# A change to a kernel

A Trainium2 kernel in raw Bass. Each change is traced through the code before it is run; then its result is given, and at the end why.

## The inputs

From the reference program:

~~~python
kernel_name = 'mk_macaron_d2_jaxref_r8_2ab22f'
~~~

The reference program's inputs, by name, type and shape:

~~~text
L0_attn_x: float32 [8, 512, 128]
L0_attn_norm_in_g: float32 [128]
L0_attn_norm_in_b: float32 [128]
L0_attn_Wqkv: float32 [6, 384, 128]
L0_attn_bqkv: float32 [6, 384]
L0_attn_Wo: float32 [6, 128, 128]
L0_attn_bo: float32 [6, 128]
L0_attn_ln1_g: float32 [6, 128]
L0_attn_ln1_b: float32 [6, 128]
L0_attn_ln2_g: float32 [6, 128]
L0_attn_ln2_b: float32 [6, 128]
L0_attn_W1: float32 [6, 512, 128]
L0_attn_b1: float32 [6, 512]
L0_attn_W2: float32 [6, 128, 512]
L0_attn_b2: float32 [6, 128]
L0_ffn_gate_w: float32 [128, 8]
L0_ffn_w1: float32 [8, 128, 512]
L0_ffn_b1: float32 [8, 512]
L0_ffn_w2: float32 [8, 512, 128]
L0_ffn_b2: float32 [8, 128]
L1_attn_Wq: float32 [128, 128]
L1_attn_Wk: float32 [128, 128]
L1_attn_Wv: float32 [128, 128]
L1_attn_Wf1: float32 [128, 8]
L1_attn_Wf2: float32 [8, 128]
L1_attn_Wg: float32 [128, 16]
L1_attn_Wo1: float32 [128, 8]
L1_attn_Wo2: float32 [8, 128]
L1_attn_ln_w: float32 [128]
L1_attn_Wout: float32 [128, 128]
L1_ffn_ln1_g: float32 [128]
L1_ffn_ln1_b: float32 [128]
L1_ffn_ln2_g: float32 [128]
L1_ffn_ln2_b: float32 [128]
L1_ffn_Wq: float32 [128, 128]
L1_ffn_bq: float32 [128]
L1_ffn_Wk: float32 [128, 128]
L1_ffn_bk: float32 [128]
L1_ffn_Wv: float32 [128, 128]
L1_ffn_bv: float32 [128]
L1_ffn_Wo: float32 [128, 128]
L1_ffn_bo: float32 [128]
L1_ffn_Wr: float32 [128, 8]
L1_ffn_br: float32 [8]
L1_ffn_e_w1: float32 [8, 128, 512]
L1_ffn_e_b1: float32 [8, 512]
L1_ffn_e_w2: float32 [8, 512, 128]
L1_ffn_e_b2: float32 [8, 128]
~~~

## The kernel

This version passes the check below. Parts that the changes do not touch are left out, as marked.

~~~python
from contextlib import ExitStack
import numpy as np
import concourse.bass as bass
from concourse import mybir
F32 = mybir.dt.float32
BF16 = mybir.dt.bfloat16
I32 = mybir.dt.int32
U32 = mybir.dt.uint32
ALU = mybir.AluOpType
ACT = mybir.ActivationFunctionType
AX_X = mybir.AxisListType.X
P = 128
BATCHES, TOKENS = 8, 512
TPB = TOKENS // P
TILES = BATCHES * TPB
HEADS, HD = 16, 8
LAYERS = 6
HID = 512
CHUNKS = HID // P
EXPERTS = 8
PAST = 125
# ... lines 22 to 27 left out
SLOT = 16
# ... lines 29 to 32 left out
class Tally:
    def __init__(self):
        self.base, self.n = 0, 0
    def value(self):
        return self.base + self.n
# ... lines 38 to 40 left out
        self.eng, self.sem = eng, sem
    def add(self, ins):
        ins.then_inc(self.sem, 1)
        self.n += 1
    def join(self):
        self.eng.wait_ge(self.sem, self.value())
    def link(self, ins):
        self.add(ins)
        self.join()
# ... lines 50 to 110 left out
class LayerPipeline:
    STAGES, UNITS, ITEMS, LEAD, LAG, SLOTS = LAYERS * BATCHES, 2 * LAYERS * BATCHES, TPB, 5, 2, 3
    D_BANKS, A_BANKS, SUMS = (0, 1, 2, 3), (4, 5, 7), 6
    def __init__(self, sem):
# ... lines 115 to 129 left out
        self.number(("D", "prep", 0))
        for use in self.first_projections():
            self.number(use)
        for m in range(self.LEAD):
            for g in range(4):
                self.number(("D", "S", m, g))
        self.number(("D", "max0", 0))
        for u in range(self.UNITS + 5):
            for i in range(self.ITEMS):
                for half in range(2):
                    for use in self.bracket(u, i, half) + self.shared(u, i, half):
                        self.number(use)
            if u % 2:
                for use in self.feed_forward(u // 2):
                    self.number(use)
# ... lines 145 to 149 left out
    def number(self, use):
        ring = self.D if use[0] == "D" else self.A
# ... lines 152 to 192 left out
        return m if 0 <= m < self.ITEMS * self.UNITS else None
class ExpertPhase:
    GROUPS, FIRST_SCALED = BATCHES, 2
    def __init__(self, sem, tag):
        self.c_ready = sem(tag + "c_ready")
        self.T_done = sem(tag + "T_done")
        self.T_ev = sem(tag + "T_ev")
        self.up_done = sem(tag + "up_done")
        self.gelu_done = sem(tag + "gelu_done")
        self.y_done = sem(tag + "y_done")
        self.acc_done = sem(tag + "acc_done")
        self.add_done = sem(tag + "add_done")
    def tile(self, use, g, i):
        return TPB * g + i if use else TPB * (TPB * (g % 2) + i) + g // 2
    def step(self, use):
        return 1 if use else TPB
    def group(self, use, g):
        return self.GROUPS * use + g
    def scaled(self, use, g):
        return use == 0 and g >= self.FIRST_SCALED
    def addition(self, g, e):
        return (g - self.FIRST_SCALED) * EXPERTS + e
    def result(self, use, g, e):
        return self.group(use, g) * EXPERTS + e
SLOTS = TILES + EXPERTS
class RoutedPhase:
    RING = 8
    GROUPS = SLOTS // TPB
    MOVES = GROUPS // 2
    CONSTANTS = 10
    MARKS = 4
    def __init__(self, sem):
        self.consts = sem("s_consts")
        self.one_hot = sem("s_one_hot")
        self.counted = sem("s_counted")
        self.routed = sem("s_routed")
        self.rows_out = sem("s_rows_out")
        self.marked = sem("s_marked")
        self.summed = sem("s_summed")
        self.inverted = sem("s_inverted")
        self.biased = sem("s_biased")
        self.x_in = [sem(f"s_x_in{g}") for g in range(self.GROUPS)]
        self.w_in = [sem(f"s_w_in{k}") for k in range(self.RING)]
        self.T_done = sem("s_T_done")
        self.T_ev = sem("s_T_ev")
        self.up_done = sem("s_up_done")
# ... lines 239 to 245 stand in the diff
    def group(self, use, g):
        return self.GROUPS * use + g
    def weights_in(self, use, j):
        return 32 * ((SLOTS // self.RING) * use + j // self.RING + 1)
class Entry:
    PAIRS = BATCHES // 2
    def __init__(self, sem):
        self.var_ready = sem("in_var_ready")
        self.rstd_ready = sem("in_rstd_ready")
        self.ready = sem("in_rows_ready")
    def roots(self, use, b):
        return self.PAIRS * use + b // 2 + 1
    def rows(self, use, b):
        return BATCHES * use + b + 1
class RecurrencePhase:
    GROUPS, CHUNK, BANKS, BY_ACT = BATCHES, P, (4, 6), ("rows", "small", "f", "gate")
    QUERIES = TOKENS - SEEN
    def __init__(self, sem):
        self.var_ready = sem("r_var_ready")
        self.rstd_ready = sem("r_rstd_ready")
        self.h_ready = sem("r_h_ready")
        self.p_done = sem("r_p_done")
        self.pa_ev = sem("r_pa_ev")
        self.st_ready = sem("r_st_ready")
        self.sg_ready = sem("r_sg_ready")
        self.st_out = sem("r_st_out")
# ... lines 272 to 284 left out
        self.cleared = sem("r_cleared")
# ... lines 286 to 292 left out
        self.use, self.consumed, counts = {}, [], [0, 0]
# ... lines 294 to 313 left out
def build(nc, d, out):
    ctx = ExitStack()
    with ctx:
        def sb(name, shape, dt=F32):
            return ctx.enter_context(nc.sbuf_tensor(name, shape, dt))
        def sem(name):
            return ctx.enter_context(nc.semaphore(name))
# ... lines 321 to 357 left out
        zero = sb("zero", [P, P])
        ones = sb("ones", [P, P])
        rt = [sb(f"rt{i}", [P, TILES, EXPERTS]) for i in range(4)]
        C = sb("C", [P, TILES, EXPERTS])
# ... lines 362 to 373 left out
        def take(*shape):
            n = int(np.prod(shape))
            v = arena[:, at[0]:at[0] + n]
            at[0] += n
            assert at[0] <= 34048
            if len(shape) == 2:
                v = v.rearrange("p (a b) -> p a b", b=shape[1])
            if len(shape) == 3:
                v = v.rearrange("p (a b c) -> p a b c", b=shape[1], c=shape[2])
            return v
        A = take(TILES, P)
        H = take(TILES, P)
# ... lines 386 to 408 left out
        junk_at = at[0]
        junk = take(4, 512)
        at[0] = TILES * P
        aws, arows, fw1s, fw2s, frows, wqks = ([aw[:], take(4, P)], [arow[:], take(4, P)], [fw1[:], take(HID)],
                                               [fw2[:], take(CHUNKS, P)], [frow[:], take(3, P)], [wqk, take(4, P)])
        hids = hid + [take(512) for _ in range(2)]
        assert at[0] <= 2 * TILES * P
        at[0] = rows_at
        PTs = PT + [take(4 * 512)]
        at[0] = spare
        junk0 = take(8, KPAD + P)
        nbos, nb2s = ([sb(f"{n}{q}", [P, 1]) for q in range(2)] for n in ("nbo", "nb2"))
        at[0] = 2 * TILES * P
        XS = take(SLOTS, P)
        owner = take(SLOTS)
        b1s = take(SLOTS, CHUNKS)
        expert_of = take(SLOTS).bitcast(I32)
        assert at[0] <= 2 * TILES * P + 2 * 2 * 2 * TOKENS + 2 * 2 * (KPAD + TOKENS)
        Y = w1.rearrange("p e (t k) -> p (e t) k", k=P)
        slot_of = C[:, 0:TPB, :].rearrange("p a b -> p (a b)").bitcast(U32)
        in_tile = A
        part = [at_PT + 4 * 512 * q for q in range(3)]
        at[0] = part[0]
        up_to = take(TILES, SLOTS)
        before = take(P)
        along = take(EXPERTS, TILES)
        full = take(TILES)
        place = take(P)
        above, low = take(TILES), take(TILES)
        token_of = take(SLOTS).bitcast(U32)
        assert at[0] <= part[1]
        at[0] = part[1]
        slots, edges, number = take(SLOTS), take(SLOTS), take(TILES)
        lane = take(8)
        tiles_of, ends, starts = take(EXPERTS), take(EXPERTS), take(EXPERTS)
        owned = take(SLOTS)
        hits = take(SLOTS, EXPERTS)
        biased = take(SLOTS * CHUNKS, EXPERTS)
        where = take(TILES)
        total = take(SLOTS)
        assert at[0] <= part[2]
        CH = RecurrencePhase.CHUNK
        at[0] = 0
        HT = take(TILES * P)
        KW = [take(CH, 2, HD) for _ in range(2)]
        assert at[0] == 2 * TILES * P
        HR = [z.rearrange("p (i k) -> p i k", k=P) for z in zT]
        at[0] = 2 * TILES * P
        UA = [take(CH, 2, HD) for _ in range(2)][::-1]
        KD, FD, VD = (take(HD, CH) for _ in range(3))
        QD = {2: take(HD, 3 * CH - (TOKENS - SEEN)), 3: take(HD, CH)}
        KT = take(CH, HD)
        FT, VT = ([take(CH, HD) for _ in range(2)] for _ in range(2))
        stk, stv, stq, stf = (take(TOKENS) for _ in range(4))
        KV = take(2, HD, HD)
        FS = take(HD, HD)
        MJ = take(HD * HD, 3)
        SH = take(STEP_RING, HD, HD)
        M1 = take(2 * HD, HD)
        XY = take(2, HD)
        OQ = take(STEP_RING, HD, HD)
        GATE = take(BATCHES, OUT)
        assert at[0] <= rows_at - 2 * TPB * P - 2 * 512
        at[0] = rows_at
        zR, small = take(TOKENS), take(TOKENS)
        shift = zR[:, 0:P]
        at[0] = junk_at
        OD = take(HD, SEEN)
        scaled = [take(TOKENS) for _ in range(2)]
        N2, RN, T1 = (frow[:, k, :] for k in range(3))
        C1 = fw1[:, 32:32 + CH]
        G1 = [fw2[:, 2 + q, :] for q in range(2)]
        at[0] = 0
        OF = take(BATCHES, SEEN)
        at[0] = 2 * TILES * P + 2 * CH * HD
        EX = take(BATCHES, TOKENS)
        assert at[0] <= 2 * TILES * P + 4 * CH * HD + 3 * HD * CH
        chunks = TOKENS // CH
        scr_k = nc.dram_tensor("scr_k", [chunks, BATCHES, P, CH], F32, kind="Internal").ap()
        scr_v = nc.dram_tensor("scr_v", [chunks, BATCHES, P, CH], F32, kind="Internal").ap()
# ... lines 489 to 496 stand in the diff
        phase = sem("phase")
        const_ready = sem("const_ready")
        sink = sem("sink")
        v_chain = sem("v_chain")
        g_chain = sem("g_chain")
        a_chain = sem("a_chain")
        var_ready = sem("var_ready")
        rstd_ready = sem("rstd_ready")
        L = LayerPipeline(sem)
        cau = AttentionPhase(sem, "c_", H)
        moe = ExpertPhase(sem, "m_")
        attn_out = sem("attn_out")
        ffn_out = sem("ffn_out")
        h_ready = sem("h_ready")
        pT_done = sem("pT_done")
        pT_ev = sem("pT_ev")
        lg_done = sem("lg_done")
        d_ready = sem("d_ready")
        e_ready = sem("e_ready")
        yb_done = sem("yb_done")
        yb_ev = sem("yb_ev")
        S1 = RoutedPhase(sem)
        E = Entry(sem)
        R = RecurrencePhase(sem)
        ENGINES = 5
        def gate(eng):
# ... lines 523 to 533 left out
        CONSTANTS = 29
# ... lines 535 to 540 left out
        def tiles(arr, b):
            return arr[:, bass.ts(b, TPB), :]
# ... lines 543 to 546 left out
        def _(sp):
# ... lines 548 to 558 left out
            def load_ffn(layer):
                q = layer % 2
                load(fw1s[q], d["ffn_w1"][layer])
                load(fw2s[q], d["ffn_w2"][layer])
                load(frows[q], d["ffn_row"][layer].partition_broadcast(P))
                load(fcols[q][:], d["ffn_col"][layer])
                load(b2cs[q][:], d["ffn_row"][layer][0].rearrange("(p a) -> p a", a=1))
            def load_router(a):
                load(eb2[:], d[a + "_b2"])
                load(gate_w[:], d[a + "_gate"])
            def load_first_biases(a):
                with nc.allow_non_contiguous_dma(reason="small bias columns"):
                    load(eb1[:], d[a + "_b1"].rearrange("e (c f) -> f e c", f=P))
            def load_experts(a):
                load(w1[:], d[a + "_w1"].rearrange("e d f -> d e f"))
                load(w2[:], d[a + "_w2"].rearrange("e (c f) d -> f e c d", f=P))
                load_first_biases(a)
            load(X[:], d["x"].rearrange("b (i p) f -> p (b i) f", p=P))
            load_router("L0")
            load_first_biases("L0")
            load(crow[:], d["crow"].partition_broadcast(P))
            load(pos[:], d["pos"].rearrange("(i p) f -> p i f", p=P))
            load(rev[:], d["rev"].partition_broadcast(P))
            load(brow[:], d["L1_br"].partition_broadcast(P))
            sp.wait_ge(loaded, n[0])
            barrier(sp, PH_SETUP)
# ... lines 585 to 594 stand in the diff
            barrier(sp, PH_MOE1)
            def routed_experts(use):
                def weights(j):
                    k = j % S1.RING
                    if j >= S1.RING:
                        sp.wait_ge(S1.down_done, S1.tile(use, j - S1.RING) + 1)
                    e = sp.value_load(expert_of[0:1, j:j + 1], min_val=0, max_val=EXPERTS - 1)
                    sp.dma_start(w1[:, k, :].unsqueeze(1),
                                 d["L0_w1"][bass.ds(e, 1)].rearrange("e d f -> d e f")).then_inc(S1.w_in[k], 16)
# ... lines 604 to 621 stand in the diff
                    sp.wait_ge(attn_out, (l - 1) * BATCHES)
                load_attention(l)
                sp.wait_ge(loaded, n[0])
                if l < LAYERS:
                    assert n[0] == attention_loaded(l)
                    if l >= 2:
                        sp.wait_ge(ffn_out, (l - 1) * BATCHES)
                    load_ffn(l)
                    sp.wait_ge(loaded, n[0])
                    assert n[0] == ffn_loaded(l)
            barrier(sp, PH_LAYERS)
            rows_out(1)
            barrier(sp, PH_MOE2)
            routed_experts(1)
            sp.wait_ge(E.var_ready, 2 * BATCHES)
            load_router("L1")
            load_experts("L1")
            load(pos[:], d["rec_w"])
            load(fw1[:, 0:8], d["rec_f1"])
            load(fw1[:, 8:16], d["rec_o1"])
            load(fw1[:, 16:32], d["rec_g"])
            load(fw2[0:8, 0, :], d["rec_f2"])
            load(fw2[64:72, 1, :], d["rec_o2"])
            load(fcol[:, 0:1], d["rec_lnw"].rearrange("(p a) -> p a", a=1))
            assert n[0] == LAST_LOADED
            def group_out(g):
# ... lines 648 to 688 left out
        def _(pool):
# ... lines 690 to 700 left out
            def constant_marks(n):
# ... lines 702 to 705 left out
                for r in range(2):
                    m = Perm[:, r, :, 0:HD]
                    pool.affine_select(out=m, in_=m, compare_op=ALU.not_equal, fill=1.0, base=-64 * r,
                                       pattern=[[-HD, 8], [-1, HD]], channel_multiplier=1).then_inc(const_ready, 1)
# ... lines 710 to 713 left out
            pool.memset(zero[:], 0.0).then_inc(const_ready, 1)
# ... lines 715 to 719 left out
            pool.affine_select(out=ident[:], in_=ident[:], compare_op=ALU.not_equal, fill=1.0, base=0,
                               pattern=[[-1, P]], channel_multiplier=1).then_inc(const_ready, 1)
            for m in (mask_win[:, P:], mask_win0[:, KPAD:], mask_cau[:, TOKENS - P:]):
                pool.affine_select(out=m, in_=m, compare_op=ALU.is_ge, fill=BIG, base=0,
                                   pattern=[[-1, P]], channel_multiplier=1).then_inc(const_ready, 1)
            pool.memset(mask_win0[:, 0:1], BIG).then_inc(const_ready, 1)
            m = mask_win0[:, 1:2]
            pool.affine_select(out=m, in_=m, compare_op=ALU.is_ge, fill=BIG, base=PAST - 1,
                               pattern=[[0, 1]], channel_multiplier=-1).then_inc(const_ready, 1)
            pool.affine_select(out=slot8[:], in_=slot8[:], compare_op=ALU.not_equal, fill=1.0, base=-HD,
                               pattern=[[-SLOT, 8]], channel_multiplier=1).then_inc(const_ready, 1)
            pool.affine_select(out=slotm[:], in_=slotm[:], compare_op=ALU.is_ge, fill=0.0, base=0,
                               pattern=[[-SLOT, 8]], channel_multiplier=1).then_inc(const_ready, 1)
            pool.wait_ge(const_ready, 26)
            pool.affine_select(out=slotm[:], in_=slotm[:], compare_op=ALU.is_ge, fill=0.0, base=HD - 1,
                               pattern=[[SLOT, 8]], channel_multiplier=-1).then_inc(const_ready, 1)
            pool.affine_select(out=mask_win[:], in_=mask_win[:], compare_op=ALU.is_ge, fill=BIG, base=PAST - P,
                               pattern=[[1, 2 * P]], channel_multiplier=-1).then_inc(const_ready, 1)
            m = mask_win0[:, KPAD:]
            pool.affine_select(out=m, in_=m, compare_op=ALU.is_ge, fill=BIG, base=PAST,
                               pattern=[[1, P]], channel_multiplier=-1).then_inc(const_ready, 1)
            pool.wait_ge(const_ready, CONSTANTS)
# ... lines 742 to 765 left out
            def layers():
                def select(m):
                    t = L.turned[m % L.ITEMS]
                    view = PTs[m % L.SLOTS][:, 0:8 * t.w].rearrange("p (h q) -> p h q", q=t.w)
                    pool.wait_ge(L.a_ev, L.A["T", m, 3] + 1)
                    a = view[:, :, 0:P]
                    pool.affine_select(out=a, in_=a, compare_op=ALU.is_ge, fill=0.0, base=0,
                                       pattern=[[0, 8], [1, P]], channel_multiplier=-1).then_inc(L.mask_done, 1)
                    pool.wait_ge(L.mask_done, 2 * m + 1)
                    a = view[:, :, PAST + 1:t.w]
                    pool.affine_select(out=a, in_=a, compare_op=ALU.is_ge, fill=0.0, base=-1,
                                       pattern=[[0, 8], [-1, t.w - PAST - 1]], channel_multiplier=1)\
                        .then_inc(L.mask_done, 1)
                def root(kind, s):
                    at = TPB * (s % BATCHES)
                    n = L.norm[kind, s]
# ... lines 782 to 786 left out
                def affine(kind, s):
                    l, b = divmod(s, BATCHES)
                    x = A[:, TPB * b:TPB * (b + 1), :]
                    rows, g = (arows[l % 2], 2) if kind == 1 else (frows[l % 2], 1)
                    pool.wait_ge(L.applied, L.norm[kind, s] + 1)
                    pool.wait_ge(L.rows_ready, 2 * l + 1 if kind == 1 else min(2 * l + 2, 2 * LAYERS - 1))
                    chain.link(pool.tensor_tensor(x, x, row(rows[:, g, :]), ALU.mult))
                    pool.tensor_tensor(x, x, row(rows[:, g + 1, :]), ALU.add)\
                        .then_inc(attn_out if kind == 1 else ffn_out, 1)
                for s in range(L.STAGES + 3):
                    for r in range(2):
                        kind, b = (1, s - 2) if r == 0 else (2, s - 3)
                        normed = 0 <= b < L.STAGES
                        if normed:
                            root(kind, b)
                        for i in range(L.ITEMS):
                            if s < L.STAGES:
                                select(L.ITEMS * (2 * s + r) + i)
                            if i == 1 and normed:
                                affine(kind, b)
                            enter(0, s, r, i)
            def attention(S, u0):
                def select(b, r, i):
                    n = S.item(u0, b, r, i)
                    t = S.turned[i]
                    heads = 4 * len(t.vs)
                    view = PT[i % 2][:, 0:heads * t.w].rearrange("p (h q) -> p h q", q=t.w)
                    pool.wait_ge(S.exp_done, 4 * n + 4 + EXP_START)
                    m = view[:, :, 0:P]
                    pool.affine_select(out=m, in_=m, compare_op=ALU.is_ge, fill=0.0, base=0,
                                       pattern=[[0, heads], [1, P]], channel_multiplier=-1)\
                        .then_inc(S.mask_done, 1)
                for b in range(BATCHES):
                    for r in range(2):
                        for i in range(S.items):
                            select(b, r, i)
                            if (r, i) == ROOT_AT and b:
                                rsqrt(TPB)
                            enter(u0 // BATCHES + 1, b, r, i)
                rsqrt(TPB)
            def routing_constants(use):
                n = S1.CONSTANTS * use
                pool.memset(before, 1.0).then_inc(S1.consts, 1)
                pool.memset(along, 1.0).then_inc(S1.consts, 1)
                pool.iota(full, pattern=[[P, TILES]], base=0, channel_multiplier=0,
                          allow_small_or_imprecise_dtypes=True).then_inc(S1.consts, 1)
                pool.iota(slots, pattern=[[1, SLOTS]], base=0, channel_multiplier=0,
                          allow_small_or_imprecise_dtypes=True).then_inc(S1.consts, 1)
                pool.iota(lane, pattern=[[0, 8]], base=0, channel_multiplier=1,
                          allow_small_or_imprecise_dtypes=True).then_inc(S1.consts, 1)
                pool.iota(edges, pattern=[[P, SLOTS]], base=0, channel_multiplier=0,
# ... lines 838 to 844 stand in the diff
                                   pattern=[[1, P]], channel_multiplier=-1).then_inc(S1.consts, 1)
                pool.memset(along[:, :, 0:1], 0.0).then_inc(S1.consts, 1)
# ... lines 847 to 868 stand in the diff
                pool.wait_ge(E.var_ready, BATCHES * use + b + count)
                chain.link(newton_rows(n, at))
                chain.link(pool.tensor_tensor(t, once, once, ALU.mult))
                chain.link(pool.tensor_tensor(t, t, mv[:, at:at + n, 1], ALU.mult))
                chain.link(pool.tensor_scalar(nv[:, 0:n], t, EPS, None, ALU.add))
                chain.link(root_of(n, twice))
                pool.tensor_tensor(twice, twice, once, ALU.mult).then_inc(E.rstd_ready, 1)
            def enter(use, b, r, i):
                if b >= E.PAIRS - 1:
# ... lines 878 to 885 stand in the diff
            pool.sem_inc(cau.exp_done, EXP_START)
            pool.sem_inc(cau.pv_done, PV_START)
            for s in (moe.T_done, moe.T_ev, moe.gelu_done, moe.acc_done):
                pool.sem_inc(s, START)
            pool.sem_inc(yb_ev, START)
            barrier(pool, PH_SETUP)
            routing_constants(0)
            rsqrt(TILES)
            barrier(pool, PH_MOE1)
            routed_experts(0)
            layers()
            barrier(pool, PH_LAYERS)
            routing_constants(1)
            rsqrt(TILES)
            barrier(pool, PH_MOE2)
            routed_experts(1)
            def recurrent_experts():
                def root(g):
                    nb = r1[:, TPB * g:TPB * (g + 1)]
                    pool.wait_ge(R.var_ready, g + 1)
                    chain.link(newton_rows(TPB, TPB * g))
                    chain.link(pool.tensor_tensor(nb, mv[:, TPB * g:TPB * (g + 1), 0], rstd[:, TPB * g:TPB * (g + 1)],
                                                  ALU.mult))
                    pool.tensor_scalar(nb, nb, -1.0, None, ALU.mult).then_inc(R.rstd_ready, 1)
                for c in range(R.GROUPS // 2):
                    root(2 * c)
# ... lines 912 to 920 left out
                pool.memset(EX, 0.0).then_inc(R.cleared, 1)
# ... lines 922 to 932 left out
            constant_marks(CONSTANTS + 6)
            pool.wait_ge(const_ready, CONSTANTS + 10)
# ... lines 935 to 938 left out
        def _(pe):
# ... lines 940 to 943 left out
            def layers():
# ... lines 945 to 965 left out
                def rows_turned(n):
# ... lines 967 to 969 left out
                    else:
                        pe.wait_ge(E.ready, E.rows(0, n))
# ... lines 972 to 1075 left out
                def values(m):
# ... lines 1077 to 1085 left out
                    for v in range(2):
                        for k, g in enumerate(T_ORDER):
                            at = 32 * (8 * r + 2 * g + v) - SLOT * v
                            x = pe.matmul(ps[32 * g:32 * g + 32, L.SUMS, t.q0:t.q0 + t.w], Vx[p][:, t.block, at:at + 32],
                                          PTs[m % L.SLOTS][:, (2 * k + v) * t.w:(2 * k + v + 1) * t.w],
# ... lines 1091 to 1144 left out
            def attention(S, u0, m0):
# ... lines 1146 to 1155 left out
                def rows_turned(b, use):
                    bank7(use)
                    pe.wait_ge(E.ready, E.rows(u0 // BATCHES + 1, b))
                    turn_rows(7, H[:, TPB * b:TPB * (b + 1), :], S.shared_done)
# ... lines 1160 to 1309 left out
            def expert_pre(v0):
# ... lines 1311 to 1321 left out
                for b in range(BATCHES):
# ... lines 1323 to 1325 left out
                    turn_rows(5 + 2 * (b % 2), H[:, TPB * b:TPB * (b + 1), :], pT_done)
# ... lines 1327 to 1330 left out
                if use < 2:
                    pe.wait_ge(S1.one_hot, use + 1)
                    pe.wait_ge(S1.consts, S1.CONSTANTS * (use + 1))
# ... lines 1334 to 1337 left out
                    for t in range(TILES):
                        if t % (TILES // S1.MARKS) == 0:
                            pe.wait_ge(S1.marked, S1.MARKS * use + t // (TILES // S1.MARKS) + 1)
                        m = pe.matmul(ps[:, 3, 0:SLOTS], in_tile[:, t, :], up_to[:, t, :], start=(t == 0),
                                      stop=(t == TILES - 1), skip_group_check=True)
                    m.then_inc(S1.summed, 1)
            def routed_experts(use):
                def turn(g):
                    n = S1.group(use, g)
# ... lines 1347 to 1349 left out
                    turn_rows(5 + g % 2, XS[:, TPB * g:TPB * (g + 1), :], S1.T_done)
                def up(j):
                    n, g = S1.tile(use, j), j // TPB
                    pe.wait_ge(S1.T_ev, S1.group(use, g) + 1)
# ... lines 1354 to 1361 left out
                def down(j):
                    n, g, i = S1.tile(use, j), j // TPB, j % TPB
                    if i == 0 and S1.group(use, g) >= 2:
                        pe.wait_ge(S1.y_ev, S1.group(use, g) - 1)
# ... lines 1366 to 1376 left out
                for j in range(SLOTS):
                    if j + 1 < SLOTS:
# ... lines 1379 to 1383 left out
            pe.wait_ge(const_ready, CONSTANTS)
# ... lines 1385 to 1393 left out
            def dense(use):
                S = moe
                order = [(e, c) for e in range(EXPERTS) for c in range(CHUNKS)]
                def turn(g):
                    pe.wait_ge(S.T_ev, S.group(use, g) + START)
# ... lines 1399 to 1402 left out
                def biases(g):
                    pe.wait_ge(S.T_ev, S.group(use, g) + 1 + START)
                    pe.wait_ge(yb_ev, S.group(use, g) + START)
# ... lines 1406 to 1411 left out
                def add(g, e):
                    pe.wait_ge(S.acc_done, S.result(use, g, e) + 2 + START)
                    m = pe.matmul(ps[:, 7, :], ident[:], scaled[e % 2], start=False, stop=e == EXPERTS - 1,
                                  skip_group_check=True)
                    m.then_inc(S.add_done, 1)
                    if e == EXPERTS - 1:
                        pe.wait_ge(S.add_done, S.addition(g, e) + 1)
                        pe.sem_inc(yb_done, 1)
# ... lines 1420 to 1531 left out
        def _(act):
# ... lines 1533 to 1535 left out
            def layers():
# ... lines 1537 to 1550 left out
                def keys(n, r):
                    bank = written("k", n, r)
                    k, bias = K[n % 2][r], colks[n // BATCHES % 2][:, r:r + 1]
                    if n % BATCHES < 2:
                        act.activation(k[:, 0:KPAD], zero[:, 0:KPAD], ACT.Identity, bias=bias)
# ... lines 1556 to 1571 left out
                def probs(m, k):
                    w = 2 * L.turned[m % L.ITEMS].w
                    bank = written("T", m, k)
                    if k == 0 and m >= L.SLOTS:
                        act.wait_ge(L.pv_done, m - L.SLOTS + 1)
                    act.activation(PTs[m % L.SLOTS][:, k * w:(k + 1) * w], bank[:, 0:w], exp, scale=-1.0)\
# ... lines 1578 to 1586 left out
                def apply(kind, s):
                    act.wait_ge(L.rstd_ready, L.norm[kind, s] + 1)
# ... lines 1589 to 1615 left out
                for u in range(L.UNITS + 6):
                    s, r = divmod(u, 2)
                    for i in range(L.ITEMS):
                        for half in range(2):
# ... lines 1620 to 1627 left out
                            if (i, half) == (1, 0):
                                kind, b = (1, s - 2) if r == 0 else (2, s - 3)
                                if 0 <= b < L.STAGES:
                                    apply(kind, b)
# ... lines 1632 to 1715 left out
            def routed_experts(use):
                def turned(g):
                    n = S1.group(use, g)
# ... lines 1719 to 1734 left out
                for j in range(SLOTS):
# ... lines 1736 to 1748 left out
            def dense(use):
                S = moe
                def turn(g):
                    act.wait_ge(S.T_done, S.group(use, g) + 1 + START)
                    act.activation(cT[g % 2][0:EXPERTS, :], ps[0:EXPERTS, 5, :], copy).then_inc(S.T_ev, 1)
                def scale(g, e):
# ... lines 1755 to 1758 left out
                    for i in range(TPB):
                        m = act.activation(scaled[e % 2][:, i * P:(i + 1) * P], ps[:, 2 + e % 2, i * P:(i + 1) * P],
                                           ACT.Identity, bias=zero[:, 0:1],
# ... lines 1762 to 1836 left out
            for b in range(2, BATCHES):
                act.wait_ge(R.y_done, b + 1)
                for i in range(TPB):
                    t = TPB * b + i
                    m = act.activation(A[:, t, :], ps[:, 4 + b % 4, i * P:(i + 1) * P], ACT.Identity,
                                       bias=zero[:, 0:1], scale=rstd[:, t:t + 1])
# ... lines 1843 to 1847 left out
        def _(dve):
# ... lines 1849 to 1876 left out
            def layers():
# ... lines 1878 to 1932 left out
                def stats(kind, s, *use):
# ... lines 1934 to 1982 left out
            def attention(S, u0, m0):
                def written(use):
                    dve.wait_ge(S.shared_done, use + 1)
                def weights():
                    if u0:
                        dve.wait_ge(const_ready, CONSTANTS + 10)
# ... lines 1989 to 1997 left out
                def project_out(b, use):
                    x = tiles(A, b)
# ... lines 2000 to 2030 left out
                def post_share(b):
                    chain.link(dve.scalar_tensor_tensor(out=tiles(X, b), in0=tiles(A, b), scalar=0.5,
                                                        in1=tiles(X, b), op0=ALU.mult, op1=ALU.add))
                def post_stats(b):
                    norm_stats(lambda t: A[:, b * TPB + t, :], TPB)
                def post_apply(b):
                    norm_wait()
                    norm_apply(lambda t: H[:, b * TPB + t, :], lambda t: A[:, b * TPB + t, :], TPB)
                def post_gain(b):
                    x = tiles(H, b)
                    chain.link(dve.tensor_tensor(x, x, row(crow[:, 2, :]), ALU.mult))
                def post_bias(b):
                    post_share(b)
                    x = tiles(H, b)
# ... lines 2045 to 2081 left out
                    stage(b, b % 2, b == 0, b == BATCHES - 1)
                b = BATCHES - 1
                sums_turned(1, 1, shared_use("od_1", m0, b, after=True))
                project_out(b, shared_use("wo", m0, b, after=True))
                for step in posts.values():
                    step(b)
            def route(use):
                by_expert = lambda a: a.rearrange("p (t e) -> p e t", e=EXPERTS)
                flat = lambda a: a.rearrange("p a b -> p (a b)")
                dve.wait_ge(S1.consts, S1.CONSTANTS * (use + 1))
                dve.wait_ge(S1.counted, use + 1)
                dve.wait_ge(S1.one_hot, use + 1)
                count = rt[0][:].rearrange("p t e -> p (t e)").rearrange("p (e t) -> p e t", t=TILES)
                upto = rt[1][:].rearrange("p t e -> p (t e)").rearrange("p (e t) -> p e t", t=TILES)
                full_tiles = rt[2][:].rearrange("p t e -> p (t e)").rearrange("p (e t) -> p e t", t=TILES)
                chosen = rt[3][:].rearrange("p t e -> p e t")
                chain.link(dve.tensor_scalar(count, by_expert(ps[:, 2, 0:TILES * EXPERTS]), float(P), None, ALU.mult))
                chain.link(dve.tensor_tensor_scan(flat(upto), flat(along), flat(count), 0.0, ALU.mult, ALU.add))
                chain.link(dve.tensor_tensor(full_tiles, upto[:, :, TILES - 1:].broadcast_to([P, EXPERTS, TILES]),
                                             full.unsqueeze(1).broadcast_to([P, EXPERTS, TILES]), ALU.is_gt))
                chain.link(dve.tensor_reduce(tiles_of, full_tiles, AX_X, ALU.add))
                chain.link(dve.tensor_tensor_scan(ends, along[:, 0, 1:1 + EXPERTS], tiles_of, 0.0, ALU.mult, ALU.add))
                chain.link(dve.tensor_tensor(starts, ends, tiles_of, ALU.subtract))
                chain.link(dve.tensor_scalar(starts, starts, float(P), None, ALU.mult))
                chain.link(dve.tensor_tensor(upto, upto, count, ALU.subtract))
                chain.link(dve.tensor_tensor(upto, upto, by_expert(ps[:, 1, 0:TILES * EXPERTS]), ALU.add))
                chain.link(dve.tensor_tensor(upto, upto, starts.unsqueeze(2).broadcast_to([P, EXPERTS, TILES]),
# ... lines 2109 to 2115 stand in the diff
                chain.link(dve.tensor_reduce(above, up_to, AX_X, ALU.add))
                chain.add(dve.tensor_tensor(up_to, up_to, number.unsqueeze(2).broadcast_to(by_tile), ALU.mult))
                chain.link(dve.scalar_tensor_tensor(out=low, in0=above, scalar=-float(P), in1=where, op0=ALU.mult,
                                                    op1=ALU.add))
                n = TILES // S1.MARKS
                for k in range(S1.MARKS):
                    of = slice(n * k, n * (k + 1))
                    dve.tensor_tensor(in_tile[:, of], place.unsqueeze(1).broadcast_to([P, n, P]),
                                      low[:, of].unsqueeze(2).broadcast_to([P, n, P]), ALU.is_equal)\
                        .then_inc(S1.marked, 1)
                over = [P, SLOTS, EXPERTS]
                chain.link(dve.tensor_tensor(hits, slots.unsqueeze(2).broadcast_to(over),
                                             ends.unsqueeze(1).broadcast_to(over), ALU.is_ge))
                chain.link(dve.tensor_reduce(owned, hits, AX_X, ALU.add))
                chain.link(dve.tensor_scalar(owned, owned, float(EXPERTS - 1), None, ALU.min))
                dve.tensor_copy(expert_of[:], owned).then_inc(S1.routed, 1)
                dve.wait_ge(S1.summed, use + 1)
                chain.link(dve.tensor_copy(total, ps[:, 3, 0:SLOTS]))
                chain.link(dve.tensor_tensor(total[:, 0:SLOTS - 1], total[:, 0:SLOTS - 1], total[:, 1:], ALU.subtract))
                dve.tensor_copy(token_of[:], total).then_inc(S1.inverted, 1)
            def tile_biases(use):
                over = [P, SLOTS, EXPERTS]
                chain.link(dve.tensor_scalar(owner, owned, lane[:, 0:1], None, ALU.is_equal))
                chain.link(dve.tensor_tensor(hits, owned.unsqueeze(2).broadcast_to(over),
                                             slots[:, 0:EXPERTS].unsqueeze(1).broadcast_to(over), ALU.is_equal))
                for c in range(CHUNKS):
                    one = biased[:, SLOTS * c:SLOTS * (c + 1), :]
                    chain.link(dve.tensor_tensor(one, hits, eb1[:, :, c].unsqueeze(1).broadcast_to(over), ALU.mult))
                    m = dve.tensor_reduce(b1s[:, :, c], one, AX_X, ALU.add)
                    if c < CHUNKS - 1:
                        chain.link(m)
                m.then_inc(S1.biased, 1)
            def routed_experts(use):
                tile_biases(use)
                for g in range(S1.GROUPS):
                    dve.wait_ge(S1.down_done, S1.tile(use, TPB * (g + 1)))
                    dve.tensor_copy(XS[:, TPB * g:TPB * (g + 1), :],
                                    ps[:, 3 + g % 2, :].rearrange("p (i k) -> p i k", k=P)).then_inc(S1.y_ev, 1)
# ... lines 2154 to 2160 stand in the diff
                chain.join()
                entry_stats(b)
            def centred(b):
                if b < 2:
                    dve.wait_ge(R.x_done, b + 1)
                else:
                    dve.wait_ge(R.z_ev, b - 1)
                    chain.link(dve.tensor_tensor(tiles(X, b), tiles(A, b), tiles(X, b), ALU.add))
                for t in range(TPB * b, TPB * (b + 1)):
                    chain.add(dve.scalar_tensor_tensor(out=X[:, t, :], in0=shift, scalar=r1[:, t:t + 1],
                                                       in1=X[:, t, :], op0=ALU.mult, op1=ALU.add))
                chain.join()
                entry_stats(b)
            def scaled(dst, b, by):
                for t in range(TPB * b, TPB * (b + 1)):
                    chain.add(dve.tensor_scalar(dst[:, t, :], X[:, t, :], mv[:, t, 0:1], by[:, t:t + 1],
                                                ALU.subtract, ALU.mult))
            def normed(use, b):
                dve.wait_ge(E.rstd_ready, E.roots(use, b))
                if use:
                    scaled(A, b, rstd)
                dst, g, shift = (H, arow[:, 2, :], row(arow[:, 3, :])) if use else (A, crow[:, 0, :], pos[:])
                scaled(dst, b, r2)
                chain.join()
                x = tiles(dst, b)
                chain.link(dve.tensor_tensor(x, x, row(g), ALU.mult))
                dve.tensor_tensor(x, x, shift, ALU.add).then_inc(E.ready, 1)
# ... lines 2188 to 2193 left out
            def enter(use, b, r, i):
                if b < E.PAIRS - 1 and i in (1, 2):
# ... lines 2196 to 2201 left out
            def expert_pre(v0, first):
                use = v0 // BATCHES
                top1 = use < 2
                if top1:
# ... lines 2206 to 2209 left out
                    for b in range(BATCHES):
                        t0 = TPB * b
                        norm_apply(lambda t: H[:, t0 + t, :], lambda t: X[:, t0 + t, :], TPB, t0)
# ... lines 2213 to 2223 left out
                chain.link(dve.tensor_tensor(rt[2][:], LG[:], wide(r1), ALU.is_equal))
# ... lines 2225 to 2227 left out
                m = dve.tensor_tensor(rt[3][:], rt[2][:], wide(r2), ALU.is_equal)
# ... lines 2229 to 2268 left out
            def add(use, g, e):
                S, n = moe, moe.result(use, g, e)
                if (g, e) == (0, 0):
                    dve.wait_ge(S.c_ready, use + 1)
                dve.wait_ge(S.y_done, n + 1)
                dve.wait_ge(S.acc_done, n + 1 + START)
                for i in range(TPB):
                    t = S.tile(use, g, i)
                    m = dve.scalar_tensor_tensor(
                        out=X[:, t, :], in0=ps[:, 2 + e % 2, i * P:(i + 1) * P],
                        scalar=C[:, t, e:e + 1], in1=X[:, t, :], op0=ALU.mult, op1=ALU.add)
                m.then_inc(S.acc_done, 1)
                if e == 3:
                    dve.wait_ge(S.acc_done, n + 2 + START)
                    add_bank(use, g)
            def add_bank(use, g):
                S, n = moe, moe.group(use, g)
# ... lines 2286 to 2402 left out
            dve.wait_ge(R.cleared, 1)
# ... lines 2404 to 2430 left out
def _lay_out(x):
# ... lines 2432 to 2456 left out
    where = np.arange(TOKENS, dtype=np.float32)[:, None]
    turn = where / np.float32(10000.0) ** (np.arange(half, dtype=np.float32)[None] / np.float32(half - 1))
    d["pos"] = np.concatenate([np.cos(turn), np.sin(turn)], 1).astype(np.float32)
    own = (np.arange(P)[:, None] // HD) % 4 == np.arange(4)[None]
    d["hm"] = np.where(own, -1.0 / np.sqrt(HD), 0.0).astype(np.float32)
    d["rev"] = np.arange(EXPERTS, 0, -1).astype(np.float32)
    return {k: np.ascontiguousarray(v) for k, v in d.items()}
def kernel(**inputs):
# ... lines 2465 to 2468 left out
    d = {k[3:-5]: nc.dram_tensor(k, v.shape, mybir.dt.from_np(v.dtype), kind="ExternalInput").ap()
         for k, v in arrays.items()}
    out = nc.dram_tensor("out_0_dram", (BATCHES, TOKENS, P), F32, kind="ExternalOutput").ap()
    build(nc, d, out)
    r = _run(nc, [arrays], core_ids=[0])
    return r.results[0]["out_0_dram"]
~~~

## The check

Each version is built for the chip and then run in the instruction-level simulator with its race detector on. The run must end, and the outputs must be finite and agree with the reference within bounds. A version can fail by a data race, a semaphore race, a deadlock, NaN or inf, wrong values, a read of memory that it has not written, or a refusal by the build. The simulator fills memory that was never written with NaN and refuses most reads of bytes that still belong to an earlier tile.

## Change 1, to the kernel above

~~~diff
--- before.py
+++ after.py
@@ -239,7 +239,8 @@
         self.gelu_done = sem("s_gelu_done")
         self.down_done = sem("s_down_done")
         self.y_ev = sem("s_y_ev")
-        self.y_out = sem("s_y_out")
+        self.cleared = sem("s_cleared")
+        self.placed = sem("s_placed")
         self.g_in = [sem(f"s_g_in{b}") for b in range(BATCHES)]
     def tile(self, use, j):
         return SLOTS * use + j
@@ -489,8 +490,8 @@
         scr_f = nc.dram_tensor("scr_f", [chunks, BATCHES, P, CH], F32, kind="Internal").ap()
         scr_q = nc.dram_tensor("scr_q", [chunks, BATCHES, P, CH], F32, kind="Internal").ap()
         scr_g = nc.dram_tensor("scr_g", [chunks, BATCHES, HEADS, CH], F32, kind="Internal").ap()
-        hs = nc.dram_tensor("hs", [TILES * P, P], F32, kind="Internal").ap()
-        ys = nc.dram_tensor("ys", [SLOTS * P, P], F32, kind="Internal").ap()
+        hs, ys = (nc.dram_tensor(name, [1 + TILES * P, P], F32, kind="Internal").ap() for name in ("hs", "ys"))
+        h_rows, y_rows = (a[1:, :].rearrange("(t p) f -> p t f", p=P) for a in (hs, ys))
         scr_o = nc.dram_tensor("scr_o", [BATCHES, P, SEEN], F32, kind="Internal").ap()
         loaded = sem("loaded")
         stored = sem("stored")
@@ -585,10 +586,11 @@
             load_attention(0)
             load_ffn(0)
             assert n[0] == LOADS_AHEAD
+            sp.dma_start(hs[0:1, :], zero[0:1, :]).then_inc(S1.cleared, 16)
             def rows_out(use):
                 for b in range(BATCHES):
                     sp.wait_ge(h_ready, BATCHES * use + b + 1)
-                    sp.dma_start(hs.rearrange("(t p) f -> p t f", p=P)[:, TPB * b:TPB * (b + 1)], tiles(H, b))\
+                    sp.dma_start(h_rows[:, TPB * b:TPB * (b + 1)], tiles(H, b))\
                         .then_inc(S1.rows_out, 16)
             rows_out(0)
             sp.wait_ge(loaded, n[0])
@@ -604,18 +606,15 @@
                     sp.dma_start(w2[:, k].unsqueeze(1),
                                  d["L0_w2"][bass.ds(e, 1)].rearrange("e (c f) d -> f e c d", f=P))\
                         .then_inc(S1.w_in[k], 16)
-                def results(k):
-                    sp.wait_ge(S1.y_ev, S1.group(use, 2 * k + 2))
-                    sp.dma_start(ys.rearrange("(j p) f -> p j f", p=P)[:, 8 * k:8 * k + 8], XS[:, 8 * k:8 * k + 8])\
-                        .then_inc(S1.y_out, 16)
                 sp.wait_ge(S1.routed, use + 1)
                 for j in range(S1.RING):
                     weights(j)
                 for j in range(S1.RING, SLOTS):
                     weights(j)
-                    if j % 8 == 7:
-                        results(j // 8 - 1)
-                results(S1.MOVES - 1)
+                sp.wait_ge(S1.placed, 16 * SLOTS * (use + 1))
+                for b in range(BATCHES):
+                    sp.dma_start(Y[:, TPB * b:TPB * (b + 1), :], y_rows[:, TPB * b:TPB * (b + 1)])\
+                        .then_inc(S1.g_in[b], 16)
             routed_experts(0)
             for l in range(1, LAYERS + 1):
                 if l >= 2:
@@ -838,7 +837,7 @@
                           allow_small_or_imprecise_dtypes=True).then_inc(S1.consts, 1)
                 pool.iota(place, pattern=[[1, P]], base=-P, channel_multiplier=0,
                           allow_small_or_imprecise_dtypes=True).then_inc(S1.consts, 1)
-                pool.iota(number, pattern=[[P, TILES]], base=0, channel_multiplier=1,
+                pool.iota(number, pattern=[[P, TILES]], base=1, channel_multiplier=1,
                           allow_small_or_imprecise_dtypes=True).then_inc(S1.consts, 1)
                 pool.wait_ge(S1.consts, n + 8)
                 pool.affine_select(out=before, in_=before, compare_op=ALU.is_ge, fill=0.0, base=-1,
@@ -847,22 +846,19 @@
             def routed_experts(use):
                 pool.wait_ge(S1.inverted, use + 1)
                 pool.wait_ge(S1.rows_out, 16 * BATCHES * (use + 1))
+                pool.wait_ge(S1.cleared, 16)
                 for j in range(SLOTS):
                     pool.indirect_dma_start(XS[:, j, :], None, hs,
                                             bass.IndirectOffsetOnAxis(ap=token_of[:, j:j + 1], axis=0))\
                         .then_inc(S1.x_in[j // TPB], 16)
                 if use == 0:
                     chain.link(pool.memset(wqks[1], 0.0))
-                pool.wait_ge(S1.y_out, 16 * S1.MOVES * (use + 1))
-                for b in range(3):
-                    gather(b)
+                for j in range(SLOTS):
+                    if j % TPB == 0:
+                        pool.wait_ge(S1.y_ev, S1.group(use, j // TPB) + 1)
+                    pool.indirect_dma_start(ys, bass.IndirectOffsetOnAxis(ap=token_of[:, j:j + 1], axis=0),
+                                            XS[:, j, :], None).then_inc(S1.placed, 16)
                 roots(use, 0, 2)
-                gather(3)
-            def gather(b):
-                for t in range(TPB * b, TPB * (b + 1)):
-                    pool.indirect_dma_start(Y[:, t, :], None, ys,
-                                            bass.IndirectOffsetOnAxis(ap=slot_of[:, t:t + 1], axis=0))\
-                        .then_inc(S1.g_in[b], 16)
             def roots(use, b, count):
                 n, at = TPB * count, TPB * b
                 once, twice, t = rstd[:, at:at + n], r2[:, at:at + n], nt[:, 0:n]
@@ -878,8 +874,6 @@
                     return
                 if (r, i) == (0, 3):
                     roots(use, 2 * b + 2, 2)
-                if use < 2 and r and i in (0, 2) and b < E.PAIRS - 2:
-                    gather(2 * b + 4 + i // 2)
             for s in (cau.od_ev, cau.shared_ev):
                 pool.sem_inc(s, START)
             pool.sem_inc(cau.max_done, MAX_START)
@@ -2109,7 +2103,6 @@
                                              ALU.add))
                 chain.link(dve.tensor_tensor(upto, upto, chosen, ALU.mult))
                 chain.link(dve.tensor_reduce(where, upto.rearrange("p e t -> p t e"), AX_X, ALU.add))
-                chain.add(dve.tensor_copy(slot_of[:], where))
                 by_tile = [P, TILES, SLOTS]
                 chain.link(dve.tensor_tensor(up_to, where.unsqueeze(2).broadcast_to(by_tile),
                                              edges.unsqueeze(1).broadcast_to(by_tile), ALU.is_ge))
@@ -2154,7 +2147,7 @@
             def entry_stats(b):
                 norm_stats(lambda t: X[:, TPB * b + t, :], TPB, TPB * b, E.var_ready)
             def summed(use, b):
-                dve.wait_ge(S1.g_in[b], 16 * TPB * (use + 1))
+                dve.wait_ge(S1.g_in[b], 16 * (use + 1))
                 for t in range(TPB * b, TPB * (b + 1)):
                     chain.add(dve.scalar_tensor_tensor(out=X[:, t, :], in0=Y[:, t, :], scalar=r1[:, t:t + 1],
                                                        in1=X[:, t, :], op0=ALU.mult, op1=ALU.add))
~~~

### Trace

1. Hunks in order.
 - `RoutedPhase`: `y_out` goes; `cleared` and `placed` come.
 - DRAM: `hs` and `ys` both become `[1 + TILES * P, P]` = [4097, 128]. `h_rows` and `y_rows` view rows 1..4096 as p, t, f.
 - SP setup: one DMA writes `hs[0:1]` from `zero[0:1]`; `rows_out` writes through `h_rows`.
 - SP `routed_experts`: `results` (XS to ys in slot order) goes; a wait on `placed`, then eight plain loads of Y from `y_rows`, each +16 on `g_in[b]`.
 - Pool constants: `number` has base 1.
 - Pool `routed_experts`: waits on `cleared`; 40 scatters of `XS[:, j, :]` into ys by `token_of`; `gather` and its calls go, those in `enter` too.
 - DVE: the `slot_of` copy goes; `summed` waits 16 * (use + 1).

2. Index arithmetic. `number[p, t]` = 1 + 128t + p, so it spans 1..4096. `total[j] - total[j+1]` leaves the number of the token at place p of slot tile j, and 0 where no token sits. The largest index, 4096, is the last row of 4097, so bounds hold. Sums reach at most 32 * 4096 = 131072, exact in fp32. In `y_rows`, token (t, p) is row 1 + 128t + p, matching `number`. `h_rows` uses the same mapping on the way out. Row, token and Y position agree.

3. Are rows of hs and ys written before they are read? Row 0 of hs is written by SP, and Pool holds at `pool.wait_ge(S1.cleared, 16)` before gathering. Its source `zero` is a Pool memset counted in `const_ready`; Pool waits `const_ready` CONSTANTS and then passes `barrier(pool, PH_SETUP)`, while SP passes PH_SETUP before the DMA. Rows 1..4096 of hs are covered by `rows_out` 16 * 8 = 128. In ys each routed token has one slot, so rows 1..4096 are each written once; row 0 is outside `y_rows`. No unwritten read is found.

4. Semaphores. `placed`: 40 DMAs, 16 each, 640 in the first use and 1280 in the second. The wait takes the full total, so partial completions of different DMAs cannot satisfy it early. `g_in[b]`: one DMA per use, 16 then 32, which matches `summed`. `cleared` receives a single 16. `y_ev` thresholds for Pool are `10 * use + g + 1`: 1 before j = 0, 6 before j = 20, 10 before j = 36; DVE increments once per group. These counts agree.

5. Can the new order stop? SP issues all weights, gated by `down_done`, and only then waits `placed`. Pool scatters need `y_ev`, which DVE gives after `down_done`; neither needs SP's Y load. `roots(use, 0, 2)` follows the scatters and needs `E.var_ready`, which follows `summed` and SP's loads. The chain has no loop. The removed `gather` calls delivered b = 0..7; SP's loop now delivers all eight.

6. Buffer reuse after removing the `y_out` wait. Y is a view of `w1`. `placed` at 640 implies all `y_ev`, hence all down products and all up products before them, so no reader of w1 remains when Y is loaded. In the second use, `load_experts("L1")` waits `E.var_ready` at 16, after `summed` has read Y. XS overlaps layer buffers; layer work enters through `E.ready`, which follows `summed`, `g_in` and `placed`, so the scatters have read XS. Gathers into XS in the second use follow the PH_LAYERS and PH_MOE2 barriers, which SP reaches after `placed`. Dropping `slot_of` leaves only an unused view of C.

7. Legality. `indirect_dma_start(ys, offset, XS[:, j, :], None)` is issued from Pool, as indirect DMA requires, with the offset on the output. One more semaphore results net; the full total lies partly in omitted lines and is not judged.

8. Do the scatters write distinct bytes? There are SLOTS * P = 40 * 128 = 5120 places and 4096 tokens, so 1024 places carry index 0. A tile holds 128, so at least eight tiles' worth of padding exists and it must span several j. Every such slot writes ys row 0. The loop is: `for j in range(SLOTS): ... pool.indirect_dma_start(ys, ...).then_inc(S1.placed, 16)`, with a wait on `y_ev` only, every fourth j. Nothing waits on `placed` between two scatters.

9. Does the Pool queue order them? The Trainium skill, under "Two DMAs through the same engine are not ordered", says that a later descriptor's completion guarantees only that earlier ones have finished reading, not writing, and that nothing orders the 16 engines. The `y_ev` waits concern DVE copies into XS, not completion of a scatter. So scatters such as j = 38 and j = 39 can write row 0 concurrently if both hold padding. Within one group of four no intervening wait exists at all. Within one scatter the skill's DMA rules also ask for unique destination indices; repeated index 0 breaks that.

10. Does the overlap spoil values? Row 0 of ys is never read, so whichever write lands is harmless. The old code only gathered with repeated sources, which is legal; the old ys writes were disjoint. The conflict is therefore new, and shows only as an unordered write-write pair in DRAM.

11. Weighing. Indices, counts, reuse and progress hold. The remaining fault is the dump row: several in-flight scatters write the same 512 bytes of `ys` with no wait between them. It has no numerical effect, so the forecast depends on the detector counting writes to unread bytes; by the definition of a race it does. A data race in ys at the first use's scatters is the likeliest first failure, with a pass the main alternative.

Verdict before the run: it fails with a data race (chance of passing: 45 in 100).

### Result

The version failed with a data race.

~~~text
RaceCondition: Single-core race (core 0)
WRITE(ys) without proper synchronization with prior op WRITE(ys) that updates s_placed to 80, but this WRITE only waited on s_placed >= 0. Both are SDMA packets (numbered per (queue, engine) ring, over the whole run, in the order their producers registered them): prior is packets on SWDGE queue 0 (qPoolDynamic) engines 8,9,10,11,12,13,14,15 (#44 on engine 0); current is packets on SWDGE queue 0 (qPoolDynamic) engines 0,1,2,3,4,5,6,7,8,9,10,11,12,13,14,15 (#49 on engine 0): the two DMAs spray these bytes over their engines differently (or the simulator does not know which engine moves which byt [cut]
Prior Instruction I-1883 :  PL DMACopy out=[dt.float32@ys_set:[[128, 4097], [1, 128]]] in=[dt.float32@arena_set+8704:[[34048, 128], [1, 128]], dt.uint32@arena_set+20332:[[34048, 128], [1, 1]], R[Pool_last_index_1881]] queue=qPoolDynamic mode=Copy oob_is_err=True cce_op=AluOpType.bypass single_packet=False ant_dge_precooked=False  update:S[s_placed]+=16
Current Instruction I-1899 :  PL DMACopy out=[dt.float32@ys_set:[[128, 4097], [1, 128]]] in=[dt.float32@arena_set+9344:[[34048, 128], [1, 128]], dt.uint32@arena_set+20337:[[34048, 128], [1, 1]], R[Pool_last_index_1897]] queue=qPoolDynamic mode=Copy oob_is_err=True cce_op=AluOpType.bypass single_packet=False ant_dge_precooked=False  update:S[s_placed]+=16
~~~

## Trying a fix

Steps 8 and 9 found this fault. The prior write, `s_placed` to 80, is the scatter of j = 4 (arena 8704 = 8192 + 4 * 128); the current one, arena 9344, is j = 9 and waited on `s_placed >= 0`. Padding in both names row 0. Distinct spill rows also cure duplicates inside one scatter, which waits cannot.

~~~diff
--- before.py
+++ after.py
@@ -427,5 +427,5 @@
         assert at[0] <= 2 * TILES * P + 2 * 2 * 2 * TOKENS + 2 * 2 * (KPAD + TOKENS)
         Y = w1.rearrange("p e (t k) -> p (e t) k", k=P)
-        slot_of = C[:, 0:TPB, :].rearrange("p a b -> p (a b)").bitcast(U32)
+        row_of = C[:, 0:SLOTS // EXPERTS, :].rearrange("p a b -> p (a b)").bitcast(U32)
         in_tile = A
         part = [at_PT + 4 * 512 * q for q in range(3)]
@@ -491,6 +491,7 @@
         scr_q = nc.dram_tensor("scr_q", [chunks, BATCHES, P, CH], F32, kind="Internal").ap()
         scr_g = nc.dram_tensor("scr_g", [chunks, BATCHES, HEADS, CH], F32, kind="Internal").ap()
-        hs, ys = (nc.dram_tensor(name, [1 + TILES * P, P], F32, kind="Internal").ap() for name in ("hs", "ys"))
-        h_rows, y_rows = (a[1:, :].rearrange("(t p) f -> p t f", p=P) for a in (hs, ys))
+        hs = nc.dram_tensor("hs", [1 + TILES * P, P], F32, kind="Internal").ap()
+        ys = nc.dram_tensor("ys", [1 + TILES * P + SLOTS * P, P], F32, kind="Internal").ap()
+        h_rows, y_rows = (a[1:1 + TILES * P, :].rearrange("(t p) f -> p t f", p=P) for a in (hs, ys))
         scr_o = nc.dram_tensor("scr_o", [BATCHES, P, SEEN], F32, kind="Internal").ap()
         loaded = sem("loaded")
@@ -857,5 +858,5 @@
                     if j % TPB == 0:
                         pool.wait_ge(S1.y_ev, S1.group(use, j // TPB) + 1)
-                    pool.indirect_dma_start(ys, bass.IndirectOffsetOnAxis(ap=token_of[:, j:j + 1], axis=0),
+                    pool.indirect_dma_start(ys, bass.IndirectOffsetOnAxis(ap=row_of[:, j:j + 1], axis=0),
                                             XS[:, j, :], None).then_inc(S1.placed, 16)
                 roots(use, 0, 2)
@@ -2126,5 +2127,11 @@
                 chain.link(dve.tensor_copy(total, ps[:, 3, 0:SLOTS]))
                 chain.link(dve.tensor_tensor(total[:, 0:SLOTS - 1], total[:, 0:SLOTS - 1], total[:, 1:], ALU.subtract))
-                dve.tensor_copy(token_of[:], total).then_inc(S1.inverted, 1)
+                chain.link(dve.tensor_copy(token_of[:], total))
+                chain.link(dve.tensor_scalar(edges, edges, float(1 + TILES * P), None, ALU.add))
+                chain.link(dve.tensor_scalar(edges, edges, lane[:, 0:1], None, ALU.add))
+                chain.link(dve.scalar_tensor_tensor(out=edges, in0=total, scalar=0.0, in1=edges, op0=ALU.is_equal,
+                                                    op1=ALU.mult))
+                chain.link(dve.tensor_tensor(edges, edges, total, ALU.add))
+                dve.tensor_copy(row_of[:], edges).then_inc(S1.inverted, 1)
             def tile_biases(use):
                 over = [P, SLOTS, EXPERTS]
~~~

A padding place (p, j) now writes row 4097 + 128j + p, at most 9216 of 9217 rows, so all 5120 destinations differ; tokens keep rows 1 to 4096 and gathers keep row 0. `edges` is free after `up_to` and Pool rebuilds it for the second use. The indices take 40 words of `C`, 32 of which `slot_of` held before. The main risks are a left-out use of `C` and a second fault in the later reuse of buffers. Chance of passing: 77 in 100.

The patched version passed the check.

The pass confirms that separate rows for padding end the write race and that the later buffer reuse holds in the check; the patched version was not run on a chip. The patch cures the fault and adds no wait between scatters. It gives up 5120 more rows of `ys`, and the gathers now wait for five more DVE instructions, since `S1.inverted` moved to the copy into `row_of`. That no left-out line needs `edges` or those columns of `C` was a guess at left-out lines.

## Why change 1 failed

The rule that decides the case is in the Trainium skill, on DMA: two DMAs are not ordered by sharing a queue or an engine, and destination indices must be unique within one DMA. A wait on the first DMA's completion semaphore orders the writes of two DMAs to the same bytes.

Before the change these lines needed no such wait. Plain DMAs wrote `ys` in slot order, each to its own rows, and the indirect DMAs only read by index, where a repeated source is legal.

A chip would likely lose nothing: `y_rows` starts at row 1, so row 0 is never read (not run).

The trace in hindsight. The forecast was right, and steps 8 and 9 decided it. The reported pair lies in two groups, so a `y_ev` wait stood between them and did not help, as step 9 said of those waits.

Step 2 counts too few tiles in "Sums reach at most 32 * 4096 = 131072": place 0 holds a token in every non-empty tile, and rounding up per expert allows 39, so this way of counting gives only 39 * 4096 = 159744, still exact in fp32.

The result settles step 11's doubt: writes to a never-read row are counted. Step 9's repeated index within one scatter is not what this message reports; the patched version removes it too. Step 7 left the semaphore total to omitted lines.

To carry over. When a gather becomes a scatter, check what index the padding entries carry: a shared dump row makes several unordered DMAs write the same bytes, and the check objects even if no one reads them.
